# A change to a kernel

A Trainium2 kernel in raw Bass. Each change is traced through the code before it is run; then its result is given, and at the end why.

## The inputs

The reference program's inputs, by name, type and shape:

~~~text
x: float32 [6250, 256]
src: int32 [100000]
dst: int32 [100000]
L0_gnn_W1: float32 [256, 512]
L0_gnn_b1: float32 [512]
L0_gnn_W2: float32 [512, 256]
L0_gnn_b2: float32 [256]
L0_ffn_Wr: float32 [256, 8]
L0_ffn_br: float32 [8]
L0_ffn_W1: float32 [8, 256, 256]
L0_ffn_b1: float32 [8, 256]
L0_ffn_g1: float32 [8, 256]
L0_ffn_be1: float32 [8, 256]
L0_ffn_m1: float32 [8, 256]
L0_ffn_v1: float32 [8, 256]
L0_ffn_W2: float32 [8, 256, 256]
L0_ffn_b2: float32 [8, 256]
L0_ffn_g2: float32 [8, 256]
L0_ffn_be2: float32 [8, 256]
L0_ffn_m2: float32 [8, 256]
L0_ffn_v2: float32 [8, 256]
L0_ffn_Wo: float32 [8, 256, 256]
L0_ffn_bo: float32 [8, 256]
~~~

## The kernel

This version passes the check below. Parts that the changes do not touch are left out, as marked.

~~~python
from contextlib import ExitStack
import concourse.bass as bass
from concourse import mybir
F32 = mybir.dt.float32
F16 = mybir.dt.float16
I32 = mybir.dt.int32
ALU = mybir.AluOpType
ACT = mybir.ActivationFunctionType
AX = mybir.AxisListType
ENG = mybir.EngineType
P = 128
N = 6250
D = 256
# ... lines 14 to 18 left out
BINS = -(-N // P)
LAST = N - (BINS - 1) * P
NPAD = BINS * P
EP, EF = 125, 800
# ... lines 23 to 30 left out
NENT = BOUND
NPAIR = NENT // 2
HE = NENT // 2
# ... lines 34 to 45 left out
def entry_plan():
# ... lines 47 to 60 left out
    plan = [[[next(order) for _ in place] for place in step] for step in plan]
    assert nhalf(0) == 1 and done == NPAIR and len(flat) == NPAIR - PRO_PAIRS
# ... lines 63 to 71 left out
def bank_users(plan):
    users = [("E", p) for p in range(PRO_PAIRS)]
    for x, places in enumerate(plan + [[[]] * 5]):
        for at in range(5):
            if at == 2 and x:
                users.append(("L", x - 1, 0))
            if at == 4 and x and halves_of(x - 1) == 2:
                users.append(("L", x - 1, 1))
            users += [("E", p) for p in places[at]]
# ... lines 81 to 87 left out
WS = 64.0
BN_NAMES = ["b1", "g1", "be1", "m1", "v1", "b2", "g2", "be2", "m2", "v2"]
def build(nc, x, src, dst, gW1, gb1, gW2, gb2, Wr, br, bn, W1, W2, Wo, bo, out):
    xn_dram = nc.dram_tensor("xn_hilo", (NPAD, 2 * D), F16, kind="Internal").ap()
    x_dram = nc.dram_tensor("x_whole_bins", (NPAD, D), F32, kind="Internal").ap()
    with ExitStack() as ctx:
        def sb(name, shape, dt):
            return ctx.enter_context(nc.sbuf_tensor(name, shape, dt))
# ... lines 96 to 99 left out
        acc = sb("acc", [P, BINS, D], F32)
        accf = acc[:].rearrange("p b d -> p (b d)")
        wsp = [sb(f"wsplit{l}", [P, EX, KD, 2, D], F16) for l in range(3)]
        wrs = sb("wrs", [P, KD, 2, EX], F16)
        gbuf = sb("gbuf", [P, SLOTS, 2 * D], F16)
        onehot = sb("onehot", [P, SLOTS, P], F16)
# ... lines 106 to 115 left out
        b3 = sb("b3", [3, D], F16)
        b3r = sb("b3r", [3, 2], F32)
        ones3 = sb("ones3", [3, P], F16)
        bosb = sb("bosb", [3 * EX, D], F32)
        bo3 = sb("bo3", [3 * EX, D], F16)
# ... lines 121 to 123 left out
        ident = sb("ident", [P, P], F32)
        iota_row = sb("iota_row", [P, P], F16)
# ... lines 126 to 128 left out
        yT = sb("yT", [P, 2, 2, KD, GT * P], F16)
        zz = sb("zz", [P, 2, 2, GT * P], F32)
        h1 = sb("h1", [P, 2, 2, KD, GT * P], F16)
        h2 = sb("h2", [P, 2, 2, KD, GT * P], F16)
# ... lines 133 to 145 left out
        wh = sb("wh", [P, GT, EX], F16)
        w3 = sb("w3", [P, GT, 3 * EX], F32)
        wT = sb("wT", [3 * EX, GT * P], F16)
        lowrow = sb("lowrow", [3 * EX, 2], F32)
        bolow = sb("bolow", [3 * EX, D], F32)
        junk = sb("junk", [P, EF], F16)
# ... lines 152 to 157 left out
        xrs = sb("xrs", [P, BINS], F32)
        xnm = sb("xnm", [P, BINS], F32)
# ... lines 160 to 165 stand in the diff
        pcoli = sb("pcoli", [P, NBLK], I32)
        pcol = sb("pcol", [P, NBLK], F32)
# ... lines 168 to 175 left out
        bbc = sb("bbc", [BINS, P], F32)
# ... lines 177 to 180 left out
        wst = h2[:].rearrange("p q a k n -> p (q a k n)").bitcast(F32).rearrange(
            "p (s k n) -> p s k n", s=4, k=KD)
        nst = onehot[:].rearrange("p e n -> p (e n)")[:, 0:4 * 2 * D].rearrange("p (s d) -> p s d", s=4)
# ... lines 184 to 188 left out
        cbi = nst[:, 0, 0:2 * (BINS + 1)].bitcast(I32)
        cbf = nst[:, 1, 0:2 * (BINS + 1)].bitcast(F32)
# ... lines 191 to 193 left out
        Mm = gb32[:, 2 * NENT:3 * NENT]
        bk = hT[:].rearrange("p k n -> p (k n)")[:, 0:NENT]
# ... lines 196 to 198 left out
        srcs = yt32[:, 1024:1024 + NENT]
        h132 = h1[:].rearrange("p a b k n -> p (a b k n)").bitcast(F32)
# ... lines 201 to 206 stand in the diff
        b1b = yt32[:, 1024:1024 + KH * P].rearrange("p (c n) -> p c n", c=KH)
        PA = ps("PA", [P, 2, 512])
        PB = ps("PB", [P, 2, 512])
        PT = ps("PT", [P, 2, 512])
        PN = ps("PN", [P, 2, D])
        PL = ps("PL", [P, 2, D])
        SHARED = (PN, PL, PT[:, 1, :].rearrange("p (a d) -> p a d", a=2))
        PQ = PT[:, 0, :]
        PQk = PQ.rearrange("p (k n) -> p k n", k=KD)
# ... lines 216 to 222 stand in the diff
            "xt_in0", "xt_in1", "x2_ready", "hs_ready", "hT_done", "hT_sb", "lin_done", "sd_ready", "y_ready",
            "yT_done", "yhi_ready", "ylo_ready", "lg_done", "ex_ready", "w_ready", "wT_done", "wT_sb",
            "bo_done", "bo_added", "l1_done", "l2_done", "l3_done", "z1_ready", "z2_ready", "lo1_ready", "lo2_ready",
            "y3_added", "out0", "out1", "ord_ready", "mem0")}
        wst_in = [sem(f"wst_in{i}") for i in range(4)]
# ... lines 228 to 232 left out
        for st in range(EX * G):
            for h in range(halves_of(st)):
                third[st, h] = len(third) + 1
        def loads_upto(g):
# ... lines 237 to 242 stand in the diff
        block = ctx.enter_context(nc.Block())
        NW = 3 * EX + 1
        def piece(n):
            if n == 3 * EX:
                return Wr.rearrange("(k p) e -> p k e", p=P), EX, wrs[:, :, 0, :], wrs[:, :, 1, :]
            l, e = n // EX, n % EX
            w = (W1, W2, Wo)[l]
            return w[e].rearrange("(k p) n -> p k n", p=P), D, wsp[l][:, e, :, 0, :], wsp[l][:, e, :, 1, :]
        @block.sync
        def _(sp):
            sp.dma_start(edges[0:EP, 0, :], src.rearrange("(p n) -> p n", p=EP)).then_inc(s["edges_in"], 16)
            sp.dma_start(edges[0:EP, 1, :], dst.rearrange("(p n) -> p n", p=EP)).then_inc(s["edges_in"], 16)
            sp.wait_ge(s["mem0"], 1)
            for c in range(4):
                sp.dma_start(acc[:, 12 * c:12 * c + 12, :], x[12 * c * P:(12 * c + 12) * P, :].rearrange(
                    "(t p) d -> p t d", p=P)).then_inc(s["x_in"], 16)
            sp.dma_start(acc[0:LAST, BINS - 1, :], x[(BINS - 1) * P:N, :]).then_inc(s["x_in"], 16)
            sp.wait_ge(s["x_in"], 16 * 5)
            for c in range(4):
                sp.dma_start(x_dram[12 * c * P:(12 * c + 12) * P, :].rearrange("(t p) d -> p t d", p=P),
                             acc[:, 12 * c:12 * c + 12, :]).then_inc(s["x_stored"], 16)
            sp.dma_start(x_dram[(BINS - 1) * P:NPAD, :], acc[:, BINS - 1, :]).then_inc(s["x_stored"], 16)
            sp.dma_start(gw1, gW1.rearrange("(k p) n -> p k n", p=P)).then_inc(s["gnnw_in"], 16)
            sp.dma_start(gw2, gW2.rearrange("(k p) n -> p k n", p=P)).then_inc(s["gnnw_in"], 16)
            for j, a in enumerate(bn):
                sp.dma_start(prm[:, j, :], a.rearrange("e (k p) -> (e k) p", p=P)).then_inc(s["small_in"], 16)
            for i in range(3):
                sp.dma_start(bosb[i * EX:(i + 1) * EX, :], bo).then_inc(s["small_in"], 16)
            sp.dma_start(br1[:], br.rearrange("(a n) -> a n", a=1)).then_inc(s["small_in"], 16)
            sp.dma_start(b2r[:], gb2.rearrange("(a n) -> a n", a=1)).then_inc(s["small_in"], 16)
            with nc.allow_non_contiguous_dma(reason="512 biases, once"):
                sp.dma_start(b1c[:], gb1.rearrange("(c p) -> p c", p=P)).then_inc(s["small_in"], 16)
            def load_weights(pieces):
                for n in pieces:
                    w, width, _, _ = piece(n)
                    if n >= 4:
                        sp.wait_ge(s["whi_ready"], n - 3)
# ... lines 280 to 293 stand in the diff
                    skip_runtime_bounds_check_because=IN_RANGE)
                for i in range(GS[g]):
                    sp.dma_start(xt[:, g % 2, i, :], x_dram[bass.ds(b[i] * P, P), :]).then_inc(s[f"xt_in{g % 2}"], 16)
            def store(g):
                _, b = nc.values_load_multi_w_load_instructions(
                    ordi[0:1, FIRST[g]:FIRST[g + 1]], engines=[ENG.SP], min_val=0, max_val=BINS - 1,
                    skip_runtime_bounds_check_because=IN_RANGE)
                sp.wait_ge(s["y3_added"], all_thirds(EX * g + EX - 1))
                for i in range(GS[g]):
                    sp.dma_start(out[bass.ds(b[i] * P, P), :], xt[:, g % 2, i, :]).then_inc(s[f"out{g % 2}"], 16)
            load_x(0)
            load_x(1)
            for g in range(G):
                store(g)
                if g + 2 < G:
                    sp.wait_ge(s[f"out{g % 2}"], loads_upto(g))
                    load_x(g + 2)
            for g in (G - 2, G - 1):
                sp.wait_ge(s[f"out{g % 2}"], loads_upto(g))
        @block.gpsimd
        def _(pool):
            c = [0]
            def step(ins):
                c[0] += 1
                ins.then_inc(s["consts"], 1)
            pool.memset(acc[:, BINS - 1, :], 0.0).then_inc(s["mem0"], 1)
            step(pool.memset(ident[:], 0.0))
            step(pool.iota(pidx[:], pattern=[[0, 1]], base=0, channel_multiplier=1))
            step(pool.iota(iri[:], pattern=[[1, P]], base=0, channel_multiplier=0))
            step(pool.iota(pcoli[:], pattern=[[1, NBLK]], base=0, channel_multiplier=NBLK))
            step(pool.memset(ones[:], 1.0))
            step(pool.memset(epsln[:], EPS_LN))
            step(pool.memset(epsbn[:], EPS_BN))
            step(pool.memset(cnt[:], 0.0))
            step(pool.iota(cbi, pattern=[[P, BINS + 1]], base=0, channel_multiplier=0))
            step(pool.iota(iotk.bitcast(I32), pattern=[[1, NENT]], base=0, channel_multiplier=0))
            pool.wait_ge(s["consts"], 10)
            step(pool.affine_select(out=ident[:], in_=ident[:], compare_op=ALU.not_equal, fill=1.0, base=0,
                                    pattern=[[-1, P]], channel_multiplier=1))
            step(pool.tensor_copy(iota_row[:], iri[:]))
            step(pool.tensor_copy(pcol[:], pcoli[:]))
# ... lines 335 to 341 stand in the diff
            def bias(ins):
                split[0] += 1
                ins.then_inc(s["bo_split"], 1)
                pool.wait_ge(s["bo_split"], split[0])
            high, low = nst[0:3 * EX, 2, 0:D], bolow[:]
            pool.wait_ge(s["small_in"], 16 * 16)
            bias(pool.tensor_scalar(lowrow[:, 1:2], bcol[0:3 * EX, :], 2 * EX - 0.5, None, ALU.is_gt))
            bias(pool.tensor_scalar(lowrow[:, 0:1], lowrow[:, 1:2], -1.0, 1.0, ALU.mult, ALU.add))
            bias(pool.tensor_copy(high, bosb[:]))
            bias(pool.tensor_tensor(low, bosb[:], high, ALU.subtract))
            bias(pool.tensor_scalar(low, low, lowrow[:, 1:2], None, ALU.mult))
            bias(pool.tensor_scalar(bosb[:], high, lowrow[:, 0:1], None, ALU.mult))
            bias(pool.tensor_tensor(bo3[:], bosb[:], low, ALU.add))
            pool.memset(ones3[:], 1.0).then_inc(s["b3_const"], 1)
            for i in range(2):
# ... lines 357 to 381 stand in the diff
                    pool.wait_ge(s["ord_ready"], 1)
                if k >= SLOTS and k % 2 == 0:
                    pool.wait_ge(s["ent_done"], k // 2 - RING + 1)
                pool.indirect_dma_start(gbuf[:, k % SLOTS, :], None, xn_dram,
                                        bass.IndirectOffsetOnAxis(dsti[:, k:k + 1], 0)).then_inc(gat[k % SLOTS], 16)
# ... lines 387 to 393 stand in the diff
                nc.scalar.activation(junk[0:EP, :], srcf[0:EP, :], ACT.Sign, bias=cntb[0:EP, b:b + 1],
                                     accum_out=cnt[0:EP, b:b + 1]).then_inc(s["counted"], 1)
            act.wait_ge(s["small_in"], 16 * 16)
            for l in range(2):
                nc.scalar.activation(prw[:, l, 0, :], prm[:, 5 * l + 4, :], ACT.Sqrt,
                                     bias=epsbn[0:2 * EX, :]).then_inc(s["bn_sqrt"], 1)
            act.wait_ge(s["x_in"], 16 * 5)
            jk = junk[:, 0:D]
            for t in range(BINS):
# ... lines 403 to 406 left out
                nc.scalar.activation(jk, acc[:, t, :], ACT.Copy, accum_out=sums[:, t:t + 1]).then_inc(s["x_summed"], 1)
            def weights_high(pieces):
                for n in pieces:
                    _, width, hi, _ = piece(n)
                    act.wait_ge(wst_in[n % 4], 16 * (n // 4 + 1))
# ... lines 412 to 418 stand in the diff
                prep(nc.scalar.activation(b1b[:, c, :], ones[:], ACT.Copy, scale=b1c[:, c:c + 1]))
            act.wait_ge(s["prep_pe"], 1)
            prep(nc.scalar.activation(w1T.rearrange("p c n -> p (c n)"), PT[:].rearrange("p a n -> p (a n)"), ACT.Copy))
            act.wait_ge(s["prep_pe"], 2)
            prep(nc.scalar.activation(W12[:], PN[:], ACT.Copy))
            prep(nc.scalar.activation(brb[:], PL[:, 1, 0:EX], ACT.Copy))
            nc.scalar.activation(b12[:], PL[:, 0, :], ACT.Copy).then_inc(s["b12_ready"], 1)
            act.wait_ge(s["b12_ready"], 1)
            act.wait_ge(s["b3_const"], 3)
            def b3_high(values, i):
                nc.scalar.activation(b3[:], values, ACT.Copy).then_inc(s["b3_part"], 1)
                act.wait_ge(s["b3_part"], i + 1)
                nc.scalar.activation(b3m[:], b3[:], ACT.Copy, scale=b3r[:, i:i + 1]).then_inc(s["b3_high"], 1)
            b3_high(b12[0:3, :], 0)
            act.wait_ge(s["prep_pe"], 3)
            for l in range(2):
                prep(nc.scalar.activation(bns[:, l, :], PT[:, 0, 32 * l:32 * l + 16], ACT.Copy))
                prep(nc.scalar.activation(bnt[:, l, :], PT[:, 0, 32 * l + 16:32 * l + 32], ACT.Copy))
            act.wait_ge(s["nmean_ready"], 1)
            for t in range(BINS):
# ... lines 439 to 442 left out
                nc.scalar.activation(jk, acc[:, t, :], ACT.Square, bias=nmean[:, t:t + 1],
                                     accum_out=sqs[:, t:t + 1]).then_inc(s["x_squared"], 1)
            act.wait_ge(s["x_squared"], BINS)
            nc.scalar.activation(xsd[:], sqs[:], ACT.Sqrt, bias=epsln[:], scale=1.0 / D).then_inc(s["xsd_ready"], 1)
            act.wait_ge(s["b3_rest"], 1)
# ... lines 448 to 460 stand in the diff
            def rows(g):
                act.wait_ge(s["acc_done"], min(2 * pairs_for(g), NENT))
                _, b = nc.values_load_multi_w_load_instructions(
# ... lines 464 to 467 left out
                for i in range(GS[g]):
                    nc.scalar.activation(hs[:, i, :], accf[:, bass.ds(b[i] * D, D)], ACT.Copy).then_inc(s["hs_ready"], 1)
            def rows_T(g, half):
# ... lines 471 to 474 left out
                nc.scalar.activation(hT[:, :, 2 * half * P:2 * half * P + w], PQk[:, :, 0:w], ACT.Copy).then_inc(s["hT_sb"], 1)
            def deviation(g):
                act.wait_ge(s["var_ready"], g + 1)
                nc.scalar.activation(sd[:, 0:GS[g]], mv[:, 0:GS[g], 1], ACT.Sqrt, bias=epsln[:]).then_inc(s["sd_ready"], 1)
            def normalise(g):
                act.wait_ge(s["nmr_ready"], g + 1)
                act.wait_ge(s["hT_done"], halves_upto(g + 1, -1))
                for i in range(GS[g]):
                    nc.scalar.activation(hs[:, i, :], xt[:, g % 2, i, :], ACT.Identity, bias=nmr[:, i:i + 1],
                                         scale=rstd[:, i:i + 1]).then_inc(s["y_ready"], 1)
            def y_high(g, half):
                w = len(bins_of(g, half)) * P
                act.wait_ge(s["yT_done"], halves_upto(g, half))
                nc.scalar.activation(yT[:, g % 2, 0, :, 2 * half * P:2 * half * P + w], PQk[:, :, 0:w],
                                     ACT.Copy).then_inc(s["yhi_ready"], 1)
            def exps(g):
                act.wait_ge(s["max_ready"], g + 1)
                for i in range(GS[g]):
                    nc.scalar.activation(ew[:, i, :], lg[:, i, :], ACT.Exp, bias=nmx[:, i:i + 1],
                                         accum_out=es[:, i:i + 1]).then_inc(s["ex_ready"], 1)
            def weights_T(g):
                act.wait_ge(s["wT_done"], g + 1)
                nc.scalar.activation(wT[:, 0:GS[g] * P], PQ[0:3 * EX, 0:GS[g] * P], ACT.Copy).then_inc(s["wT_sb"], 1)
            def z1(x, h):
# ... lines 499 to 503 left out
                nc.scalar.activation(h1[:, e % 2, 0, h, 0:w], PA[:, h, 0:w], ACT.Relu, bias=sh, scale=sc)
                nc.scalar.activation(PA[:, h, 0:w], PA[:, h, 0:w], ACT.Relu, bias=sh,
                                     scale=sc).then_inc(s["z1_ready"], 1)
            def z2(x, h):
# ... lines 508 to 510 left out
                    act.wait_ge(s["l3_done"], all_thirds(x - 2))
                sc, sh = bns[:, 1, 2 * e + h:2 * e + h + 1], bnt[:, 1, 2 * e + h:2 * e + h + 1]
                nc.scalar.activation(h2[:, e % 2, 0, h, 0:w], PB[:, h, 0:w], ACT.Relu, bias=sh, scale=sc)
# ... lines 514 to 520 stand in the diff
            deviation(0)
            normalise(0)
            for half in range(nhalf(0)):
                y_high(0, half)
            act.wait_ge(s["wlo_ready"], NW)
# ... lines 526 to 557 left out
        def _(dve):
# ... lines 559 to 573 left out
            def batch_norm():
# ... lines 575 to 582 left out
                for l in range(2):
                    b_, g_, be_, m_ = [prm[:, 5 * l + i, :] for i in range(4)]
                    own(V.tensor_tensor(prw[:, l, 1, :], prw[:, l, 1, :], g_, ALU.mult), False)
                    own(V.tensor_tensor(prw[:, l, 0, :], b_, m_, ALU.subtract), l == 1)
                own(V.tensor_scalar(prw[:, :, 2, :], prw[:, :, 1, :], 1.0 / WS, None, ALU.mult), False)
                own(V.tensor_tensor(prw[:, :, 3, :], prw[:, :, 0, :], prw[:, :, 1, :], ALU.mult))
# ... lines 589 to 597 left out
            def halves(src_, dst_, width, m, mirror):
                a = src_[:, 0:width].rearrange("p (b m) -> p b m", m=m)
                o = dst_[:, 0:width].rearrange("p (b m) -> p b m", m=m)
# ... lines 601 to 609 left out
            def schedule():
                nS = [0]
                def st(ins, wait=True):
                    nS[0] += 1
                    ins.then_inc(s["sched_dve"], 1)
                    if wait:
                        dve.wait_ge(s["sched_dve"], nS[0])
                dve.wait_ge(s["sched_pe"], 1)
                st(V.tensor_scalar(smi[:, 0:2], PL[0:BINS, 0, 0:2], -0.5, E_EDGES / 2.0, ALU.mult, ALU.add))
                st(V.tensor_scalar(smi[:, 2:3], smi[:, 0:1], 7, None, ALU.logical_shift_right), False)
                st(V.tensor_scalar(sm[:, 0:1], smi[:, 1:2], 127.0, None, ALU.add))
                st(V.tensor_copy(smi[:, 3:4], sm[:, 0:1]))
                st(V.tensor_scalar(smi[:, 4:5], smi[:, 3:4], 7, None, ALU.logical_shift_right))
                st(V.tensor_copy(sm[:, 1:2], smi[:, 2:3]), False)
                st(V.tensor_copy(sm[:, 2:3], smi[:, 4:5]), False)
                st(V.memset(sm[:, 4:5], 1.0))
                st(V.tensor_tensor(sm[:, 3:4], sm[:, 2:3], sm[:, 1:2], ALU.subtract))
                st(V.scalar_tensor_tensor(out=sm[:, 5:6], in0=sm[:, 3:4], scalar=64.0, in1=bcol[0:BINS, :],
                                          op0=ALU.mult, op1=ALU.add))
                st(V.tensor_scalar(mb[:], ones[0:BINS, 0:BINS], sm[:, 5:6], None, ALU.mult))
                assert nS[0] == SCHED_B
                yield
                dve.wait_ge(s["sched_pe"], 2)
                st(V.tensor_scalar(Lm[:], PL[0:BINS, 0, 0:BINS], sm[:, 5:6], None, ALU.is_gt))
                yield
                dve.wait_ge(s["sched_pe"], 3)
                st(V.tensor_copy(sm[:, 6:8], PL[0:BINS, 1, 0:2]))
                st(V.tensor_tensor(sm[:, 8:9], sm[:, 6:7], sm[:, 3:4], ALU.add), False)
                st(V.tensor_tensor(sm[:, 9:10], sm[:, 1:2], sm[:, 6:7], ALU.subtract), False)
                st(V.tensor_scalar(Rm[:], iota_row[0:BINS, 0:BINS], sm[:, 7:8], None, ALU.is_equal), False)
                st(V.tensor_scalar(bbc[:], ones[0:BINS, :], bcol[0:BINS, :], None, ALU.mult))
                st(V.tensor_scalar(dbc[:], ones[0:BINS, :], sm[:, 9:10], None, ALU.mult), False)
                st(V.tensor_scalar(Mm[0:BINS, :], iotk[0:BINS, :], sm[:, 6:7], None, ALU.is_ge))
                st(V.scalar_tensor_tensor(out=Mm[0:BINS, :], in0=iotk[0:BINS, :], scalar=sm[:, 8:9],
                                          in1=Mm[0:BINS, :], op0=ALU.is_lt, op1=ALU.mult))
                assert nS[0] == SCHED_M
# ... lines 646 to 652 stand in the diff
                st(V.tensor_scalar(bofs[0:1, :, 0:EPC], bk[0:1, :].rearrange("p (c m) -> p c m", m=EPC), float(D),
                                   None, ALU.mult))
                assert nS[0] == SCHED_T
                yield
                dve.wait_ge(s["sched_pe"], 5)
                st(V.tensor_copy(ordi[0:1, 0:BINS], PN[0:1, 0, 0:BINS]))
                for blk in range(NBLK):
                    V.tensor_scalar(PmA[:, blk * SLOTS:(blk + 1) * SLOTS], tk[:, 0:SLOTS], pcol[:, blk:blk + 1], None,
                                    ALU.is_equal).then_inc(s["firsts"], 1)
                for blk in range(2):
                    V.tensor_scalar(Pm[blk % 2], tk[:, SLOTS:], pcol[:, blk:blk + 1], None,
# ... lines 664 to 670 stand in the diff
                V.tensor_scalar(gray[:, 2:3], pidx[:], 1, None, ALU.bitwise_and).then_inc(s["diag"], 1)
                dve.wait_ge(s["diag"], 3)
# ... lines 673 to 676 left out
                V.tensor_scalar(sgn[:], gray[:, 2:10], -2.0, 1.0, ALU.mult, ALU.add).then_inc(s["diag"], 1)
                dve.wait_ge(s["diag"], 11)
                for j in range(7):
                    V.tensor_scalar(dsg[:, j, :], ident[:], sgn[:, 1 + j:2 + j], None, ALU.mult).then_inc(s["diag"], 1)
# ... lines 681 to 690 left out
            for level in range(1, 11):
                m = 1 << level
                width = -(-EF // m) * m
                if level == 6:
                    partition_signs()
                if level == 10:
                    V.tensor_scalar(keyf[1 - cur[0]], keyf[cur[0]], sgn[:, 0:1], None, ALU.mult).then_inc(s["sorted_step"], 1)
# ... lines 698 to 701 left out
                while d >= 2:
                    if level == 10 and d == 2:
                        last_step(keyf[cur[0]], keyf[1 - cur[0]], 2)
                    else:
                        halves(keyf[cur[0]], keyf[1 - cur[0]], width, d, d == m)
                    cur[0] = 1 - cur[0]
                    d //= 2
            pieces = schedule()
            for j in range(1, 8):
# ... lines 711 to 724 left out
                for d in range(j - 1, 0, -1):
                    if d == 1:
                        last_step(keyf[cur[0]], keyf[1 - cur[0]], 2)
# ... lines 728 to 733 stand in the diff
                if j in (5, 7):
                    next(pieces)
                o = keyf[1 - cur[0]]
                dve.wait_ge(s["turned"], 4 * (j - 1) + 3)
                V.tensor_copy(khalf[:], PB[:, 0, :]).then_inc(s["sorted_step"], 1)
# ... lines 739 to 741 left out
                compare(khalf[:], PB[:, 1, :], o[:, 0:512], o[:, 512:SW])
                cur[0] = 1 - cur[0]
                for d in range(9, 0, -1):
                    if d == 1 and j < 7:
                        last_step(keyf[cur[0]], keyf[1 - cur[0]], 2)
                    else:
                        halves(keyf[cur[0]], keyf[1 - cur[0]], SW, 1 << d, False)
# ... lines 749 to 755 stand in the diff
            def onehots(p):
                for k in (2 * p, 2 * p + 1):
# ... lines 758 to 769 left out
            dve.wait_ge(s["firsts"], NBLK + 3)
            V.tensor_copy(srcs[:, first_columns], srcs[:, first_columns].bitcast(I32)).then_inc(s["firsts"], 1)
# ... lines 772 to 779 stand in the diff
                                ALU.is_equal).then_inc(s["select"], 1)
                if blk == 3:
# ... lines 782 to 786 left out
            for i in range(2):
                V.tensor_copy(pat[:, SLOTS + i * RE:SLOTS + (i + 1) * RE], PT[:, i, 0:RE]).then_inc(s["select"], 1)
# ... lines 789 to 792 left out
            def other_rows():
# ... lines 794 to 798 left out
                V.scalar_tensor_tensor(out=srel[:, SLOTS:], in0=bk[:, SLOTS:], scalar=-float(P), in1=srcs[:, SLOTS:],
                                       op0=ALU.mult, op1=ALU.add).then_inc(s["select"], 1)
                dve.wait_ge(s["select"], NBLK + 6)
            regs = [None]
            def load_bins(c):
                _, regs[0] = nc.values_load_multi_w_load_instructions(
# ... lines 805 to 843 left out
            def shift(g):
# ... lines 845 to 847 left out
                V.scalar_tensor_tensor(out=nmr[:, 0:T], in0=mv[:, 0:T, 0], scalar=-1.0, in1=rstd[:, 0:T],
                                       op0=ALU.mult, op1=ALU.mult).then_inc(s["nmr_ready"], 1)
            def y_low(g, half):
# ... lines 851 to 853 left out
                V.tensor_tensor(yT[:, g % 2, 1, :, at_], PQk[:, :, 0:w], yT[:, g % 2, 0, :, at_],
                                ALU.subtract).then_inc(s["ylo_ready"], 1)
            def maxima(g):
                T = GS[g]
                dve.wait_ge(s["lg_done"], g + 1)
                for i in range(T):
                    own(V.scalar_tensor_tensor(out=lg[:, i, :], in0=PQ[:, i * EX:(i + 1) * EX], scalar=1.0 / WS,
                                               in1=brb[:], op0=ALU.mult, op1=ALU.add), i == T - 1)
                own(V.tensor_reduce(mx[:, 0:T], lg[:, 0:T, :], AX.X, ALU.max))
                V.tensor_scalar(nmx[:, 0:T], mx[:, 0:T], -1.0, None, ALU.mult).then_inc(s["max_ready"], 1)
            def router(g):
# ... lines 865 to 867 left out
                for i in range(T):
                    own(V.tensor_scalar(wn[:, i, :], ew[:, i, :], er[:, i:i + 1], None, ALU.mult), i == T - 1)
            def router_parts(g):
# ... lines 871 to 874 left out
                own(V.tensor_scalar(w64[:, g % 2, 0:T, :], wn[:, 0:T, :], 1.0 / WS, None, ALU.mult))
                own_at[g] = count[0]
                V.tensor_tensor(w3[:, 0:T, EX:2 * EX], wn[:, 0:T, :], wh[:, 0:T, :], ALU.subtract).then_inc(s["w_ready"], 1)
# ... lines 878 to 885 left out
            def lo1(x, h):
                e, w = x % EX, GS[x // EX] * P
                dve.wait_ge(s["z1_ready"], 2 * x + h + 1)
                V.tensor_tensor(h1[:, e % 2, 1, h, 0:w], PA[:, h, 0:w], h1[:, e % 2, 0, h, 0:w],
                                ALU.subtract).then_inc(s["lo1_ready"], 1)
            def lo2(x, h):
                e, w = x % EX, GS[x // EX] * P
                dve.wait_ge(s["z2_ready"], 2 * x + h + 1)
                V.tensor_tensor(h2[:, e % 2, 1, h, 0:w], PB[:, h, 0:w], h2[:, e % 2, 0, h, 0:w],
                                ALU.subtract).then_inc(s["lo2_ready"], 1)
            def weigh(x, half):
# ... lines 897 to 907 left out
                for i in range(2 * half, min(2 * half + 2, T)):
                    ins = V.scalar_tensor_tensor(out=xt[:, par, i, :], in0=bank(("L", x, half))[:, i % 2, :],
                                                 scalar=w64[:, par, i, e:e + 1],
                                                 in1=xt[:, par, i, :], op0=ALU.mult, op1=ALU.add)
                ins.then_inc(s["y3_added"], 1)
            def weights_low(pieces):
                for n in pieces:
                    _, width, hi, lo = piece(n)
                    dve.wait_ge(s["whi_ready"], n + 1)
                    dve.wait_ge(s["wlo_ready"], n)
                    V.tensor_tensor(lo, wst[:, n % 4, :, 0:width], hi, ALU.subtract).then_inc(s["wlo_ready"], 1)
            for p in range(PRO_PAIRS):
                weights_low(range(W_FIRST + 2 * max(p - 2, 0), min(W_FIRST + 2 * max(p - 1, 0), NW)))
# ... lines 921 to 988 left out
        def _(pe):
            T_ = nc.tensor
# ... lines 991 to 997 stand in the diff
                                            gw1[:, k, c * P:(c + 1) * P], ident[:])
                last.then_inc(s["prep_pe"], 1)
                pe.wait_ge(s["prep_act"], KH + 1)
                for m in range(KD):
                    for c in range(KH):
                        T_.matmul(PN[:, m, :], w1T[:, c, m * P:(m + 1) * P], gw2[:, c, :], start=c == 0, stop=c == KH - 1)
                pe.wait_ge(s["small_in"], 16 * 16)
                for c in range(KH):
                    T_.matmul(PL[:, 0, :], b1b[:, c, :], gw2[:, c, :], start=c == 0, stop=False)
                T_.matmul(PL[:, 0, :], ones[0:1, :], b2r[:], start=False, stop=True)
                T_.matmul(PL[:, 1, 0:EX], ones[0:1, :], br1[:], start=True, stop=True).then_inc(s["prep_pe"], 1)
                pe.wait_ge(s["prep_dve"], 2)
                for l in range(2):
                    for q in range(2):
                        last = T_.transpose(PT[:, 0, (2 * l + q) * 16:(2 * l + q) * 16 + 16], prw[:, l, 2 + q, :],
                                            ident[0:2 * EX, 0:2 * EX])
                last.then_inc(s["prep_pe"], 1)
            upto = [0]
            def at(n):
                upto[0] = n
                return n
            def warm(bank):
                n = turn_at[sum(t <= upto[0] for t in turn_at)]
                if n - upto[0] < WARM_GAP:
                    return
# ... lines 1023 to 1029 stand in the diff
                warm(pa)
                for hf in range(2):
                    pe.wait_ge(s["sorted_step"], at(next(turn)))
                    for b in range(4 * hf, 4 * hf + 4):
                        last = T_.matmul(pa[:, b * P:(b + 1) * P], keyf[cur][:, b * P:(b + 1) * P], dsg[:, j - 1, :],
                                         start=True, stop=True)
                    last.then_inc(s["turned"], 1)
                if j == 5:
                    pe.wait_ge(s["sched_dve"], SCHED_B)
                    T_.matmul(PL[0:BINS, 0, 0:BINS], mb[:], ident[0:BINS, 0:BINS], start=True,
                              stop=True).then_inc(s["sched_pe"], 1)
                if j == 6:
# ... lines 1042 to 1062 stand in the diff
                    pe.wait_ge(s["counted"], BINS + 1)
                    T_.matmul(PL[0:BINS, 0, 0:1], cnt[:, 0:BINS], ones[:, 0:1], start=True, stop=True)
                    T_.matmul(PL[0:BINS, 0, 1:2], cnt[:, 1:BINS + 1], ones[:, 0:1], start=True,
                              stop=True).then_inc(s["sched_pe"], 1)
# ... lines 1067 to 1072 stand in the diff
            for blk in range(NBLK):
# ... lines 1074 to 1079 stand in the diff
                    last = T_.matmul(PT[:, i, 0:RE], keyf[SORTED_IN][:, blk * P:(blk + 1) * P],
                                     Pm[blk % 2][:, i * RE:(i + 1) * RE], start=blk == 0, stop=blk == NBLK - 1)
                last.then_inc(s["sched_pe"], 1)
# ... lines 1083 to 1091 left out
            def entries(p):
# ... lines 1093 to 1097 left out
                for i in range(2):
# ... lines 1099 to 1101 left out
                    T_.matmul(to[:, i, :], onehot[:, m, :], gbuf[:, m, 0:D], start=True, stop=False)
                    last = T_.matmul(to[:, i, :], onehot[:, m, :], gbuf[:, m, D:2 * D], start=False, stop=True)
                last.then_inc(s["ent_done"], 1)
            def rows_T(g, half):
# ... lines 1106 to 1110 left out
                for i in bins_of(g, half):
                    for k in range(KD):
                        last = T_.transpose(PQk[:, k, i % 2 * P:(i % 2 + 1) * P], hs[:, i, k * P:(k + 1) * P], ident[:])
                last.then_inc(s["hT_done"], 1)
            def linear(g, half):
# ... lines 1116 to 1118 left out
                for i in bins_of(g, half):
                    for k in range(KD):
                        T_.matmul(PQ[:, (i % 2) * D:(i % 2) * D + D], hT[:, k, i * P:(i + 1) * P],
                                  W12[:, k, :], start=k == 0, stop=False)
                    last = T_.matmul(PQ[:, (i % 2) * D:(i % 2) * D + D], ones3[:], b3[:],
                                     start=False, stop=True)
                last.then_inc(s["lin_done"], 1)
            def y_T(g, half):
# ... lines 1127 to 1130 left out
                for i in bins_of(g, half):
                    for k in range(KD):
                        last = T_.transpose(PQk[:, k, i % 2 * P:(i % 2 + 1) * P], hs[:, i, k * P:(k + 1) * P], ident[:])
                last.then_inc(s["yT_done"], 1)
            def logits(g):
                pe.wait_ge(s["yhi_ready"], halves_upto(g + 1, -1))
                pe.wait_ge(s["ylo_ready"], halves_upto(g + 1, -1))
                for i in range(GS[g]):
                    n = 0
                    for k in range(KD):
                        for wp, yp in PASSES:
                            last = T_.matmul(PQ[:, i * EX:(i + 1) * EX], yT[:, g % 2, yp, k, i * P:(i + 1) * P],
# ... lines 1143 to 1145 left out
            def weights_T(g):
                pe.wait_ge(s["w_ready"], g * 3 + 3)
                for i in range(GS[g]):
                    last = T_.transpose(PQ[0:3 * EX, i * P:(i + 1) * P], w3[:, i, :], ident[:])
                last.then_inc(s["wT_done"], 1)
            def biases(g, half):
# ... lines 1152 to 1154 left out
                for i in bins_of(g, half):
                    last = T_.matmul(PQ[:, (i % 2) * D:(i % 2) * D + D], wT[:, i * P:(i + 1) * P], bo3[:],
                                     start=True, stop=True)
                last.then_inc(s["bo_done"], 1)
            def L1(x, h):
# ... lines 1160 to 1164 left out
                for k in range(KD):
                    for wp, yp in PASSES:
                        last = T_.matmul(PA[:, h, 0:w], wsp[0][:, e, k, wp, h * P:(h + 1) * P],
# ... lines 1168 to 1170 left out
            def L2(x, h):
# ... lines 1172 to 1179 left out
                for k in range(KD):
                    for wp, yp in PASSES:
                        last = T_.matmul(PB[:, h, 0:w], wsp[1][:, e, k, wp, h * P:(h + 1) * P],
# ... lines 1183 to 1185 left out
            def L3(x, half):
# ... lines 1187 to 1193 left out
                for i in range(2 * half, min(2 * half + 2, GS[g])):
                    n = 0
                    for k in range(KD):
                        for wp, yp in PASSES:
                            last = T_.matmul(to[:, i % 2, :], h2[:, e % 2, yp, k, i * P:(i + 1) * P],
# ... lines 1199 to 1210 left out
            pe.wait_ge(s["wlo_ready"], NW)
# ... lines 1212 to 1260 left out
IN_RANGE = ("a bin is a sum of at most BINS - 1 ones of the schedule's masks, or the place of the one in a row "
# ... lines 1262 to 1265 left out
PLACES = {0: (), 1: (2,), 2: (0, 3), 3: (0, 2, 4), 4: (0, 1, 2, 4), 5: (0, 1, 2, 3, 4)}
SCHED_B = 11
# ... lines 1268 to 1273 stand in the diff
LOCAL_CUR = 56 % 2
SORTED_IN = (56 + 28 + 70) % 2
# ... lines 1276 to 1293 left out
~~~

## The check

Each version is built for the chip and then run in the instruction-level simulator with its race detector on. The run must end, and the outputs must be finite and agree with the reference within bounds. A version can fail by a data race, a semaphore race, a deadlock, NaN or inf, wrong values, a read of memory that it has not written, or a refusal by the build. The simulator fills memory that was never written with NaN and refuses most reads of bytes that still belong to an earlier tile.

## Change 1, to the kernel above

~~~diff
--- before.py
+++ after.py
@@ -160,6 +160,8 @@
         epsln = sb("epsln", [P, 1], F32)
         epsbn = sb("epsbn", [P, 1], F32)
         ones = sb("ones", [P, P], F32)
+        nid = sb("nid", [P, P], F16)
+        wid = sb("wid", [P, P], F32)
         pidx = sb("pidx", [P, 1], I32)
         gray = sb("gray", [P, 10], I32)
         sgn = sb("sgn", [P, 8], F32)
@@ -201,6 +203,7 @@
         Pm = [h132[:, i * NENT:i * NENT + 2 * RE] for i in range(2)]
         PmA = junk[:].bitcast(F32)[:, 0:NBLK * SLOTS]
         xt32 = xt[:].rearrange("p a t d -> p (a t d)")
+        nsx = xt32.bitcast(F16).rearrange("p (s d) -> p s d", s=8)
         gw1 = xt32[:, 0:KD * HID].rearrange("p (k n) -> p k n", k=KD)
         gw2 = xt32[:, 1024:1024 + KH * D].rearrange("p (k n) -> p k n", k=KH)
         w1T = hT[:].rearrange("p k n -> p (k n)").rearrange("p (c n) -> p c n", c=KH)
@@ -216,7 +219,7 @@
         s = {n: sem(n) for n in (
             "edges_in", "x_in", "gnnw_in", "small_in", "consts", "keys", "sorted_step", "turned", "diag",
             "srcf_ready", "counted", "x_summed", "nmean_ready", "x_squared", "var_ready", "xsd_ready", "xrs_ready",
-            "xnm_ready", "x_stored", "xn_ready", "xnhi_ready", "xnlo_ready", "nst_stored0", "nst_stored1",
+            "xnm_ready", "x_stored", "xn_ready", "xnhi_ready", "xnd_done", "wd_done", "xnlo_ready", "nst_stored0", "nst_stored1",
             "nst_stored2", "nst_stored3", "whi_ready", "wlo_ready",
             "prep_pe", "prep_dve", "prep_act", "firsts", "first_ready", "prep_own", "bn_sqrt", "sched_dve", "sched_pe", "b12_ready", "b3_const", "b3_part", "b3_high", "b3_rest",
             "oh_ready", "select", "own", "nmr_ready", "max_ready", "bo_split", "ent_done", "acc_done",
@@ -237,6 +240,10 @@
             return 16 * sum(GS[i] for i in range(g % 2, g + 1, 2))
         def all_thirds(x):
             return third[x, halves_of(x) - 1]
+        def rest(n):
+            return PT[:, n % 2, :].rearrange("p (a d) -> p a d", a=2)
+        def twos(n):
+            return range(2 * n, min(2 * n + 2, BINS))
         def bank(user):
             return SHARED[place_of[user] % len(SHARED)]
         turn_at = []
@@ -280,14 +287,18 @@
                         sp.wait_ge(s["wlo_ready"], n - 3)
                     sp.dma_start(wst[:, n % 4, :, 0:width], w).then_inc(wst_in[n % 4], 16)
             load_weights(range(W_FIRST + 4))
-            for t in range(BINS):
-                sp.wait_ge(s["xnhi_ready"], t + 1)
-                sp.wait_ge(s["xnlo_ready"], t + 1)
-                sp.dma_start(xn_dram[t * P:(t + 1) * P, :], nst[:, t % 4, :]).then_inc(s[f"nst_stored{t % 4}"], 16)
+            for n in range(TWOS):
+                w = len(twos(n))
+                sp.wait_ge(s["xnhi_ready"], n + 1)
+                sp.wait_ge(s["xnlo_ready"], n + 1)
+                sp.dma_start(xn_dram[2 * n * P:(2 * n + w) * P, :].rearrange("(t p) d -> p t d", p=P),
+                             nsx[:, 2 * (n % 4):2 * (n % 4) + w, :]).then_inc(s[f"nst_stored{n % 4}"], 16)
             load_weights(range(W_FIRST + 4, NW))
             sp.wait_ge(s["x_stored"], 16 * 5)
             sp.wait_ge(s["ord_ready"], 1)
             sp.wait_ge(s["prep_pe"], 3)
+            for i in range(4):
+                sp.wait_ge(s[f"nst_stored{i}"], 16 * ((TWOS - 1 - i) // 4 + 1))
             def load_x(g):
                 _, b = nc.values_load_multi_w_load_instructions(
                     ordi[0:1, FIRST[g]:FIRST[g + 1]], engines=[ENG.SP], min_val=0, max_val=BINS - 1,
@@ -335,7 +346,9 @@
             step(pool.tensor_copy(bcol[:], pidx[:]))
             step(pool.tensor_copy(tk, iotk.bitcast(I32)))
             step(pool.tensor_copy(cbf, cbi))
-            pool.wait_ge(s["consts"], 16)
+            step(pool.tensor_scalar(nid[:], ident[:], -1.0, None, ALU.mult))
+            step(pool.tensor_scalar(wid[:], ident[:], WS, None, ALU.mult))
+            pool.wait_ge(s["consts"], 18)
             step(pool.tensor_copy(iotk, tk))
             step(pool.tensor_scalar(cntb[:], cbf, -1.0, 0.5, ALU.mult, ALU.add))
             split = [0]
@@ -357,25 +370,15 @@
                 pool.tensor_scalar(b3r[:, i:i + 1], bcol[0:3, :], i + 0.5, None, ALU.is_gt).then_inc(s["b3_const"], 1)
             pool.wait_ge(s["x_summed"], BINS)
             pool.tensor_scalar(nmean[:], sums[:], -1.0 / D, None, ALU.mult).then_inc(s["nmean_ready"], 1)
-            def weights_low(pieces):
-                for n in pieces:
-                    _, width, hi, lo = piece(n)
-                    pool.wait_ge(s["whi_ready"], n + 1)
-                    pool.tensor_tensor(lo, wst[:, n % 4, :, 0:width], hi, ALU.subtract).then_inc(s["wlo_ready"], 1)
-            weights_low(range(W_FIRST))
             pool.wait_ge(s["b3_high"], 1)
             pool.tensor_tensor(b3w[:], b12[0:3, :], b3m[:], ALU.subtract).then_inc(s["b3_rest"], 1)
             pool.wait_ge(s["xrs_ready"], 1)
             pool.wait_ge(s["nmean_ready"], 1)
             pool.tensor_tensor(xnm[:], nmean[:], xrs[:], ALU.mult).then_inc(s["xnm_ready"], 1)
-            for t in range(BINS):
-                pool.wait_ge(s["xnhi_ready"], t + 1)
-                pool.tensor_tensor(nst[:, t % 4, D:2 * D], acc[:, t, :], nst[:, t % 4, 0:D],
-                                   ALU.subtract).then_inc(s["xnlo_ready"], 1)
             pool.wait_ge(s["b3_high"], 2)
             pool.tensor_tensor(b3w[:], b3w[:], b3m[:], ALU.subtract).then_inc(s["b3_rest"], 1)
             for i in range(4):
-                pool.wait_ge(s[f"nst_stored{i}"], 16 * ((BINS - 1 - i) // 4 + 1))
+                pool.wait_ge(s[f"nst_stored{i}"], 16 * ((TWOS - 1 - i) // 4 + 1))
             pool.wait_ge(s["first_ready"], 1)
             for k in range(NENT):
                 if k == TK_SLOT or k == SLOTS:
@@ -387,7 +390,7 @@
         @block.scalar
         def _(act):
             act.wait_ge(s["srcf_ready"], 1)
-            act.wait_ge(s["consts"], 18)
+            act.wait_ge(s["consts"], 20)
             for b in range(BINS + 1):
                 if b:
                     act.wait_ge(s["counted"], b)
@@ -412,7 +415,17 @@
                     part = wst[:, n % 4, :, 0:width]
                     nc.scalar.activation(hi, part, ACT.Copy, scale=WS)
                     nc.scalar.activation(part, part, ACT.Copy, scale=WS).then_inc(s["whi_ready"], 1)
-            weights_high(range(W_FIRST))
+            def first_low(n):
+                _, _, _, lo = piece(n)
+                act.wait_ge(s["wd_done"], n + 1)
+                nc.scalar.activation(lo, rest(n), ACT.Copy).then_inc(s["wlo_ready"], 1)
+            for n in range(W_FIRST):
+                _, width, hi, _ = piece(n)
+                act.wait_ge(wst_in[n % 4], 16 * (n // 4 + 1))
+                nc.scalar.activation(hi, wst[:, n % 4, :, 0:width], ACT.Copy, scale=WS).then_inc(s["whi_ready"], 1)
+                if n:
+                    first_low(n - 1)
+            first_low(W_FIRST - 1)
             def prep(ins):
                 ins.then_inc(s["prep_act"], 1)
             for c in range(KH):
@@ -448,13 +461,25 @@
             b3_high(b3w[:], 1)
             act.wait_ge(s["xnm_ready"], 1)
             act.wait_ge(s["x_stored"], 16 * 5)
-            for t in range(BINS):
-                nc.scalar.activation(acc[:, t, :], acc[:, t, :], ACT.Identity, bias=xnm[:, t:t + 1],
-                                     scale=xrs[:, t:t + 1]).then_inc(s["xn_ready"], 1)
-                if t >= 4:
-                    act.wait_ge(s[f"nst_stored{t % 4}"], 16 * (t // 4))
-                act.wait_ge(s["xn_ready"], t + 1)
-                nc.scalar.activation(nst[:, t % 4, 0:D], acc[:, t, :], ACT.Copy).then_inc(s["xnhi_ready"], 1)
+            def xn_low(n):
+                act.wait_ge(s["xnd_done"], n + 1)
+                w = len(twos(n))
+                nc.scalar.activation(nsx[:, 2 * (n % 4):2 * (n % 4) + w, D:2 * D], rest(n)[:, 0:w, :],
+                                     ACT.Copy).then_inc(s["xnlo_ready"], 1)
+            for n in range(TWOS):
+                for t in twos(n):
+                    nc.scalar.activation(acc[:, t, :], acc[:, t, :], ACT.Identity, bias=xnm[:, t:t + 1],
+                                         scale=xrs[:, t:t + 1]).then_inc(s["xn_ready"], 1)
+                if n >= 4:
+                    act.wait_ge(s[f"nst_stored{n % 4}"], 16 * (n // 4))
+                act.wait_ge(s["xn_ready"], twos(n)[-1] + 1)
+                w = len(twos(n))
+                nc.scalar.activation(nsx[:, 2 * (n % 4):2 * (n % 4) + w, 0:D], acc[:, 2 * n:2 * n + w, :],
+                                     ACT.Copy).then_inc(s["xnhi_ready"], 1)
+                if n >= 2:
+                    xn_low(n - 2)
+            for n in (TWOS - 2, TWOS - 1):
+                xn_low(n)
             act.wait_ge(s["b3_rest"], 2)
             nc.scalar.activation(b3[:], b3w[:], ACT.Copy).then_inc(s["b3_part"], 1)
             weights_high(range(W_FIRST, NW))
@@ -514,7 +539,6 @@
                 nc.scalar.activation(PB[:, h, 0:w], PB[:, h, 0:w], ACT.Relu, bias=sh,
                                      scale=sc).then_inc(s["z2_ready"], 1)
             act.wait_ge(s["ord_ready"], 1)
-            act.wait_ge(s["xnlo_ready"], BINS)
             rows(0)
             for half in range(nhalf(0)):
                 rows_T(0, half)
@@ -646,7 +670,7 @@
                 yield
                 dve.wait_ge(s["sched_pe"], 4)
                 for i in range(2):
-                    st(V.tensor_copy(bk[:, i * HE:(i + 1) * HE], PT[:, i, 0:HE]), False)
+                    st(V.tensor_copy(bk[:, i * HE:(i + 1) * HE], PB[:, i, 0:HE]), False)
                     st(V.tensor_tensor(tk[:, i * HE:(i + 1) * HE], iotk[:, i * HE:(i + 1) * HE],
                                        (PN, PL)[i][:].rearrange("p a d -> p (a d)")[:, 0:HE], ALU.add), False)
                 dve.wait_ge(s["sched_dve"], nS[0])
@@ -664,7 +688,7 @@
                                     ALU.is_equal).then_inc(s["select"], 1)
                 yield
             def partition_signs():
-                dve.wait_ge(s["consts"], 18)
+                dve.wait_ge(s["consts"], 20)
                 V.tensor_scalar(gray[:, 0:1], pidx[:], 1, None, ALU.logical_shift_right).then_inc(s["diag"], 1)
                 dve.wait_ge(s["diag"], 1)
                 V.tensor_tensor(gray[:, 1:2], gray[:, 0:1], pidx[:], ALU.bitwise_xor).then_inc(s["diag"], 1)
@@ -728,6 +752,8 @@
                     else:
                         halves(keyf[cur[0]], keyf[1 - cur[0]], SW, 1 << d, False)
                     cur[0] = 1 - cur[0]
+                    if j == 6 and d == 2:
+                        next(pieces)
                 if j == 4:
                     dve.wait_ge(s["xsd_ready"], 1)
                     V.reciprocal(xrs[:], xsd[:]).then_inc(s["xrs_ready"], 1)
@@ -749,7 +775,7 @@
                     cur[0] = 1 - cur[0]
                 if j == 1:
                     batch_norm()
-                if 4 <= j < 7:
+                if 4 <= j < 6:
                     next(pieces)
             turn_at.append(cnt_[0])
             assert cur[0] == SORTED_IN
@@ -772,8 +798,6 @@
             dve.wait_ge(s["firsts"], NBLK + 4)
             V.scalar_tensor_tensor(out=srel[:, first_columns], in0=bk[:, first_columns], scalar=-float(P),
                                    in1=srcs[:, first_columns], op0=ALU.mult, op1=ALU.add).then_inc(s["firsts"], 1)
-            for i in range(4):
-                dve.wait_ge(s[f"nst_stored{i}"], 16 * ((BINS - 1 - i) // 4 + 1))
             for blk in range(2, NBLK):
                 dve.wait_ge(s["sched_pe"], 6 + blk - 1)
                 V.tensor_scalar(Pm[blk % 2], tk[:, SLOTS:], pcol[:, blk:blk + 1], None,
@@ -991,7 +1015,7 @@
             pa, pb = [x_[:].rearrange("p a n -> p (a n)") for x_ in (PA, PB)]
             def prep():
                 pe.wait_ge(s["gnnw_in"], 32)
-                pe.wait_ge(s["consts"], 18)
+                pe.wait_ge(s["consts"], 20)
                 for k in range(KD):
                     for c in range(KH):
                         last = T_.transpose(PT[:, c // 2, (c % 2) * D + k * P:(c % 2) * D + k * P + P],
@@ -1023,7 +1047,25 @@
                 pe.wait_ge(s["sorted_step"], at(n - WARM_GAP + 2))
                 for _ in range(WARM_N):
                     T_.matmul(bank[:, 0:P], ident[:], ones[:], start=True, stop=True)
+            def rows_rest(pairs):
+                for n in pairs:
+                    pe.wait_ge(s["xnhi_ready"], n + 1)
+                    if n >= 2:
+                        pe.wait_ge(s["xnlo_ready"], n - 1)
+                    w = len(twos(n))
+                    T_.matmul(rest(n)[:, 0:w, :], ident[:], acc[:, 2 * n:2 * n + w, :], start=True, stop=False)
+                    T_.matmul(rest(n)[:, 0:w, :], nid[:], nsx[:, 2 * (n % 4):2 * (n % 4) + w, 0:D], start=False,
+                              stop=True).then_inc(s["xnd_done"], 1)
+            def weights_rest(pieces):
+                for n in pieces:
+                    _, width, hi, _ = piece(n)
+                    pe.wait_ge(s["whi_ready"], n + 1)
+                    if n >= 2:
+                        pe.wait_ge(s["wlo_ready"], n - 1)
+                    T_.matmul(rest(n), wid[:], wst[:, n % 4, :, 0:width], start=True, stop=False)
+                    T_.matmul(rest(n), nid[:], hi, start=False, stop=True).then_inc(s["wd_done"], 1)
             pe.wait_ge(s["diag"], 18)
+            pe.wait_ge(s["consts"], 20)
             turn = iter(turn_at)
             cur = LOCAL_CUR
             for j in range(1, 8):
@@ -1042,21 +1084,27 @@
                     pe.wait_ge(s["prep_act"], KH + 7)
                     pe.wait_ge(s["sched_dve"], SCHED_M)
                     for i in range(2):
-                        T_.matmul(PT[:, i, 0:HE], bbc[:], Mm[0:BINS, i * HE:(i + 1) * HE], start=True, stop=True)
+                        T_.matmul(PB[:, i, 0:HE], bbc[:], Mm[0:BINS, i * HE:(i + 1) * HE], start=True, stop=True)
                         last = T_.matmul((PN, PL)[i][:].rearrange("p a d -> p (a d)")[:, 0:HE], dbc[:],
                                          Mm[0:BINS, i * HE:(i + 1) * HE], start=True, stop=True)
                     last.then_inc(s["sched_pe"], 1)
                 if j == 7:
                     pe.wait_ge(s["sched_dve"], SCHED_T)
                     T_.matmul(PN[:, 0, 0:BINS], bbc[:], Rm[:], start=True, stop=True).then_inc(s["sched_pe"], 1)
+                weights_rest(W_AT.get((j, "A"), ()))
+                rows_rest(XN_AT.get((j, "A"), ()))
                 cur = (cur + j) % 2
                 warm(pb)
+                if j == 6:
+                    pe.wait_ge(s["sched_dve"], SCHED_T - 1)
                 for hf in range(2):
                     pe.wait_ge(s["sorted_step"], at(next(turn)))
                     for b in range(4 * hf, 4 * hf + 4):
                         last = T_.transpose(pb[:, b * P:(b + 1) * P], keyf[cur][:, b * P:(b + 1) * P], ident[:])
                     last.then_inc(s["turned"], 1)
+                weights_rest(W_AT.get((j, "B"), ()))
                 if j == 2:
+                    pe.wait_ge(s["wlo_ready"], W_FIRST)
                     prep()
                 if j == 4:
                     pe.wait_ge(s["b12_ready"], 1)
@@ -1067,6 +1115,7 @@
                 if j == 5:
                     pe.wait_ge(s["sched_dve"], SCHED_B + 1)
                     T_.matmul(PL[0:BINS, 1, 0:2], Lm[:], sm[:, 3:5], start=True, stop=True).then_inc(s["sched_pe"], 1)
+                rows_rest(XN_AT.get((j, "B"), ()))
             pe.wait_ge(s["firsts"], NBLK)
             warm(pb)
             pe.wait_ge(s["sorted_step"], next(turn))
@@ -1074,6 +1123,7 @@
                 last = T_.matmul(PL[:, 1, 0:SLOTS], keyf[SORTED_IN][:, blk * P:(blk + 1) * P],
                                  PmA[:, blk * SLOTS:(blk + 1) * SLOTS], start=blk == 0, stop=blk == NBLK - 1)
             last.then_inc(s["sched_pe"], 1)
+            pe.wait_ge(s["xnlo_ready"], TWOS)
             for blk in range(NBLK):
                 pe.wait_ge(s["select"], blk + 1)
                 for i in range(2):
@@ -1268,6 +1318,16 @@
 SCHED_M = SCHED_B + 9
 SCHED_T = SCHED_M + 5
 W_FIRST = 12
+TWOS = (BINS + 1) // 2
+def shares(table):
+    at, first = {}, 0
+    for level, turn, n in table:
+        at[level, turn] = range(first, first + n)
+        first += n
+    return at, first
+W_AT, w_all = shares([(1, "B", 7), (2, "A", 5)])
+XN_AT, xn_all = shares([(4, "B", 4), (5, "A", 3), (5, "B", 5), (6, "A", 3), (6, "B", 5), (7, "A", 4), (7, "B", 1)])
+assert w_all == W_FIRST and xn_all == TWOS
 WARM_GAP = 10
 WARM_N = 10
 PASSES = [(0, 0), (0, 1), (1, 0)]
~~~

### Trace

1. The diff, in order.
- SBUF: new `nid` [128,128] F16 (256 B) and `wid` F32 (512 B); `nsx`, a view of `xt` as 8 slots of 512 F16.
- Semaphores: `xnd_done`, `wd_done` added. Helpers: `rest(n)` = PT bank n%2, `twos(n)` = one or two bins.
- sync: normalised rows stored two bins at a time from `nsx`; `load_x` waits for all `nst_stored`.
- gpsimd: two more constants (`consts` 18, then 20); its `weights_low` and row subtractions removed; store counts use TWOS.
- scalar: first 12 weights and all rows take their low part from PT; `xnlo_ready` wait before `rows(0)` removed.
- vector: `bk` read from PB instead of PT; the fourth schedule piece moved to j=6, d==2; `nst_stored` waits removed.
- tensor: `rows_rest`, `weights_rest` into PT; schedule product into PB; waits SCHED_T-1, `wlo_ready` 12, `xnlo_ready` TWOS.
- constants: TWOS and the two share tables.

2. Counts. BINS=49, TWOS=25. W_AT gives n=0..6 at (1,B) and 7..11 at (2,A), 12 in all. XN_AT gives 4+3+5+3+5+4+1=25. Both asserts hold. Constants: 10 steps, then 6 old and 2 new =18, then `iotk` and `cntb` =20. The new multiplies read `ident` after its `affine_select` on the same engine; is that ordered? `affine_select` is an earlier Pool instruction over the same partitions, and the Trainium skill's GPSIMD Engine Reference has each core serve its own 16 partitions of each instruction, so no other core's data is read. The passing `tensor_copy(cbf, cbi)` neighbours do not bear on it.

3. Weights. n=0: scalar waits `wst_in0` 16, writes hi, `whi_ready` 1; PE multiplies `wid` by `wst` slot 0, adds `nid` times hi, `wd_done` 1; scalar, after hi of n=1, reads PT bank 0 and gives `wlo_ready` 1. n=2: PE waits `wlo_ready` 1 before reusing bank 0. n=11: PE waits `wlo_ready` 10. Sync reloads slot n%4 after `wlo_ready` n-3, so n=4 waits for 1, after PE's read of slot 0. Result WS·w−hi is what the low part needs. Output is [128,2,256] =512 fp32, one bank. PE enters with `consts` 20 met.

4. Does `prep` meet PT still in use? `pe.wait_ge(s["wlo_ready"], W_FIRST)` stands before it: all 12 reads are done. Scalar reads `bns`/`bnt` from PT[:,0] in the same queue before any `xnhi_ready`, and ScalarE is strict FIFO; PE needs `xnhi_ready` 1 for the first row pair. Closed.

5. Rows. n=0: bins 0,1 in `acc`, `nsx` slots 0,1. `xn_ready` 2, then `xnhi_ready` 1. PE writes bank 0 from `acc` and hi; `xnd_done` 1; scalar's `xn_low(0)` is issued after n=2's hi. PE n=2 waits `xnlo_ready` 1. n=4 waits `nst_stored0` 16 before slots 0,1 are rewritten; the store waited for both high and low, and low waited for PE's read. n=24: one bin, `w`=1, slot 0; `rest(n)[:,0:1,:]`. Final low pair is 23, 24. Final store count for i=0: (24)//4+1=7; for i=3: 21//4+1=6. These match n%4 occurrences.

6. `nsx` over `xt` also overlies `gw1` and `gw2`. Scalar reaches the rows after `b12_ready`, itself after `prep_pe` 2, so PE has finished both. `load_x` overwrites `xt` only after all stores. Closed.

7. PT at the end: select products wait `xnlo_ready` 25, which covers scalar's last reads. The schedule product no longer touches PT.

8. The schedule product now in PB, at j=6. PE's A part writes `PB[:, i, 0:HE]` after `SCHED_M`, increments `sched_pe` to 4. DVE reads with `st(V.tensor_copy(bk[:, i * HE:(i + 1) * HE], PB[:, i, 0:HE]), False)`, now issued at `if j == 6 and d == 2`. Older PB content was consumed by j=5's step, before the A turn of j=6. The next pb transposes are guarded: SCHED_T-1 = SCHED_M+4, the two `bk` copies and two `tk` adds. But what stands between the write and that wait?

9. The printed order is: product into PB, `weights_rest`, `rows_rest`, `cur = ...`, `warm(pb)`, then `if j == 6: pe.wait_ge(s["sched_dve"], SCHED_T - 1)`. `warm` writes `T_.matmul(bank[:, 0:P], ident[:], ones[:], start=True, stop=True)` ten times, that is PB bank 0, columns 0..127: exactly the first columns of the schedule product. Its only gates are the gap test and `sorted_step` at n−8.

10. Does `warm` return early at j=6? `upto` is the second A turn, call it t; n is the first B turn. Between them DVE issues the cross step, d=5,4,3,2, and part of d=1. The body of `halves` is left out; a minimum and a maximum per step is two increments each. The cross step is one copy and two compares for each half =6, d=5..2 give 8 (t+14), the first half of `last_step` 2: n about t+16. The gap 16 is at least WARM_GAP=10, so `warm` runs and waits only for t+8, after d=5.

11. Where is DVE then? It reads PB after issuing d=2, about t+14. So at t+8, with d=4, 3 and 2 still ahead of the read, PE may overwrite PB[:,0,0:128]. `rows_rest` for (6,"A") may delay PE through `xnhi_ready`, but it orders nothing against DVE's read. `sched_pe` orders the product before the read and says nothing of `warm`. In the usual timing the filler lands first and `bk` gets ones in 128 columns; otherwise it can meet the copy in one bank, which the PSUM page calls a collision.

12. Deadlock? DVE's piece waits `sched_pe` 4, PE issues it before `warm`, and PE's later SCHED_T-1 is reached by DVE before its B turn. The row chain reaches scalar and sync without needing that turn. No cycle appears.

13. Weighing. The weight and row pipelines close at their waits. The filler matmul into PB before the SCHED_T-1 wait is unordered with VectorE's reads of PB; the one uncertainty is the left-out increment count in step 10. The race detector should meet this before the wrong bin numbers reach an output. Forecast: a data race on PB.

Verdict before the run: it fails with a data race (chance of passing: 15 in 100).

### Result

The version failed with a data race.

~~~text
RaceCondition: Single-core race (core 0)
READ(ident) without proper synchronization with prior op WRITE(ident) which is Pool instruction #17, but this READ is only synchronized with Pool instructions through #16.
Prior Instruction I-1189 :  PL TensorScalarAffineSelect out=[dt.float32@ident_set:[[128, 128], [1, 128]]] in=[R[Pool_val_1065353216_1190], dt.float32@ident_set:[[128, 128], [1, 128]]] base=0 pattern=[[-1, 128]] channel_multiplier=1 compare_op=AluOpType.not_equal fill_value=nan  update:S[consts]++1
Current Instruction I-1197 :  PL TensorScalarPtr out=[dt.float16@nid_set:[[128, 128], [1, 128]]] in=[dt.float32@ident_set:[[128, 128], [1, 128]], -1] op0=AluOpType.mult reverse0=False op1=AluOpType.bypass reverse1=False apply_transpose=False is_tensor_scalar_addr=False is_scalar_tensor_tensor=False is_tensor_tensor_scan=False negate_second_output=False  update:S[consts]++1
~~~

## Trying a fix

The read is `step(pool.tensor_scalar(nid[:], ident[:], -1.0, None, ALU.mult))`, instruction I-1197; the write is I-1189, the `affine_select` of `ident`, Pool instruction #17. Pool last waited at `pool.wait_ge(s["consts"], 10)`, which counts only the first ten steps; the select is the eleventh, so the read is synchronised only through #16. Step 2 took queue order as enough. The change placed both `nid` and `wid` ahead of the next wait. They need a wait that counts the select: the old wait for 16 covers it and every step then issued, so moving both behind it leaves no uncounted increment. Step 9 shows another access without its wait: `warm(pb)` overwrites the product in `PB` before `SCHED_T - 1` is awaited. That wait belongs before it.

~~~diff
--- before.py
+++ after.py
@@ -347,7 +347,7 @@
             step(pool.tensor_copy(tk, iotk.bitcast(I32)))
             step(pool.tensor_copy(cbf, cbi))
+            pool.wait_ge(s["consts"], 16)
             step(pool.tensor_scalar(nid[:], ident[:], -1.0, None, ALU.mult))
             step(pool.tensor_scalar(wid[:], ident[:], WS, None, ALU.mult))
-            pool.wait_ge(s["consts"], 18)
             step(pool.tensor_copy(iotk, tk))
             step(pool.tensor_scalar(cntb[:], cbf, -1.0, 0.5, ALU.mult, ALU.add))
@@ -1095,7 +1095,7 @@
                 rows_rest(XN_AT.get((j, "A"), ()))
                 cur = (cur + j) % 2
-                warm(pb)
                 if j == 6:
                     pe.wait_ge(s["sched_dve"], SCHED_T - 1)
+                warm(pb)
                 for hf in range(2):
                     pe.wait_ge(s["sorted_step"], at(next(turn)))
~~~

Sixteen steps precede the Pool wait, the select among them; four follow, so the consumers' count of 20 still holds. At j=6 the four copies and adds that SCHED_T - 1 counts finish before the filler touches PB, and VectorE reaches them without needing the B turn, so no cycle arises. The remaining risk is the removed `nst_stored` waits, which may have ordered left-out accesses, and left-out increment counts. A pass is somewhat more likely than not. Chance of passing: 64 in 100.

The patched version passed the check.

The run confirms that the kernel passes with both hunks; it was not run on a chip. The first hunk cures the reported fault: the wait is real and the total stays 20. The second was never run alone and is unproven; that `warm(pb)` overwrites the product rests on step 10's guess at left-out increments. It holds the filler at j=6 until VectorE's reads of the product end.

## Why change 1 failed

The deciding rule comes from the message: a read of an earlier Pool instruction's output needs a wait, direct or through another engine, that covers its completion, or an explicit drain, even on the same engine. Before the change no Pool instruction read `ident` after the select, and the other engines waited for `consts` 18.

The GPSIMD page says that a core starts its next instruction once it finishes its share, and warns of partitions that a different core wrote. Both operands start at partition 0 with 128 rows, so each core reads what it wrote. For this pair likely only the checker objects. No chip run shows it.

The trace in hindsight. The forecast of a data race held, but by a wrong cause: the reported pair is on `ident`, not PB. Step 2 raised that pair and let it go on "no other core's data is read", which is true of the cores but does not satisfy the checker. False: step 13, "The race detector should meet this before the wrong bin numbers reach an output", with PB as the forecast; it stopped at `ident`. False too, in step 13: "the one uncertainty is the left-out increment count in step 10", since the pair of step 2 had no wait either. The counts printed in steps 2 to 5 recompute correctly.

The `warm(pb)` fault of steps 9 to 11 was not reported, since the run stopped at `ident`. In the patched version the SCHED_T - 1 wait precedes `warm(pb)`, so its pass does not test that order. The gap of 16 rests on left-out lines of `halves` and the cross step, so neither run settles whether the filler would have been issued there.

To carry over. When a Pool instruction is added that reads another Pool instruction's output, look before it for an explicit drain or a wait, direct or through another engine, that covers the producer's completion; matching cores and partitions do not satisfy the race detector.
